# A change to a kernel

A Trainium2 kernel in raw Bass. Each change is traced through the code before it is run; then its result is given, and at the end why.

## The inputs

From the reference program:

~~~python
kernel_name = 'mk_gnn_ffn_d2_gnn_r8_9b8248'
~~~

The reference program's inputs, by name, type and shape:

~~~text
x: float32 [6250, 256]
src: int32 [100000]
dst: int32 [100000]
edge_attr_128: float32 [100000, 128]
L0_gnn_W: float32 [256, 8, 32]
L0_gnn_att_src: float32 [8, 32]
L0_gnn_att_dst: float32 [8, 32]
L0_gnn_bias: float32 [256]
L0_ffn_gamma: float32 [256]
L0_ffn_beta: float32 [256]
L0_ffn_Wr: float32 [256, 8]
L0_ffn_br: float32 [8]
L0_ffn_W1: float32 [8, 256, 512]
L0_ffn_b1: float32 [8, 512]
L0_ffn_W2: float32 [8, 512, 256]
L0_ffn_b2: float32 [8, 256]
L1_gnn_W_edge: float32 [128, 256]
L1_gnn_b_edge: float32 [256]
L1_gnn_W1: float32 [256, 256]
L1_gnn_b1: float32 [256]
L1_gnn_W2: float32 [256, 256]
L1_gnn_b2: float32 [256]
L1_gnn_eps: float32 []
L1_gnn_gamma: float32 [256]
L1_gnn_beta: float32 [256]
L1_ffn_router_w1: float32 [256, 128]
L1_ffn_router_b1: float32 [128]
L1_ffn_router_w2: float32 [128, 6]
L1_ffn_router_b2: float32 [6]
L1_ffn_expert_w1: float32 [6, 256, 256]
L1_ffn_expert_b1: float32 [6, 256]
L1_ffn_expert_w2: float32 [6, 256, 256]
L1_ffn_expert_b2: float32 [6, 256]
L1_ffn_expert_w3: float32 [6, 256, 256]
L1_ffn_expert_b3: float32 [6, 256]
~~~

## The kernel

This version passes the check below. Parts that the changes do not touch are left out, as marked.

~~~python
import concourse.bass as bass
from concourse import mybir
from contextlib import ExitStack
fp32 = mybir.dt.float32
bf16 = mybir.dt.bfloat16
i32 = mybir.dt.int32
u32 = mybir.dt.uint32
ALU = mybir.AluOpType
ACT = mybir.ActivationFunctionType
AX = mybir.AxisListType
P = 128
N = 6250
D = 256
KD = D // P
E = 100000
HEADS = 8
HD = D // HEADS
# ... lines 18 to 24 left out
CB = 8
# ... lines 26 to 34 left out
HC = CB // 2
# ... lines 36 to 41 left out
RT = 7
# ... lines 43 to 45 left out
HW = HD + 1
MSG = HEADS * HW
SC = 2 * CB
# ... lines 49 to 67 left out
    mem.used = []
# ... lines 69 to 74 left out
    before = eng.snap(further + body)
# ... lines 76 to 78 left out
def phase_load(nc, mem, a):
    with ExitStack() as ctx:
        sem = lambda n: new_semaphore(nc, mem, ctx, n)
        zeroed, made, loaded = sem("ld_zeroed"), sem("ld_made"), sem("ld_loaded")
        block = ctx.enter_context(nc.Block())
        @block.gpsimd
        def _(pool):
            pool.memset(mem.ident[:, :], 1.0).then_inc(made, 1)
            pool.wait_ge(made, 1)
            pool.affine_select(out=mem.ident[:, :], in_=mem.ident[:, :], compare_op=ALU.is_equal, fill=0.0,
                               base=0, pattern=[[-1, P]], channel_multiplier=1).then_inc(made, 1)
            pool.memset(mem.perm[:, :, :], 1.0).then_inc(made, 1)
            pool.wait_ge(made, 3)
            for w, (base, sign) in enumerate(((1, -1), (-P, 1))):
                pool.affine_select(out=mem.perm[:, w, 0:P].rearrange("p (h c) -> p h c", c=SC),
                                   in_=mem.perm[:, w, 0:P].rearrange("p (h c) -> p h c", c=SC),
                                   compare_op=ALU.is_equal, fill=0.0, base=base, pattern=[[sign * SC, HEADS], [sign, SC]],
                                   channel_multiplier=1).then_inc(made, 1)
                pool.affine_select(out=mem.perm[:, w, P:VW], in_=mem.perm[:, w, P:VW],
                                   compare_op=ALU.is_equal, fill=0.0, base=-(SC - 1) * (1 - w), pattern=[[-SC, HEADS]],
                                   channel_multiplier=1).then_inc(made, 1)
            pool.wait_ge(made, 7)
            pool.memset(mem.perm[:, :, 0:P].rearrange("p w (h c) -> p w h c", c=SC)[:, :, :, 0], 0.0).then_inc(made, 1)
            pool.iota(mem.iota_row[:, :], pattern=[[1, P]], base=0, channel_multiplier=0,
                      allow_small_or_imprecise_dtypes=True).then_inc(made, 1)
            pool.iota(mem.node_id[:, :], pattern=[[P, NT]], base=0, channel_multiplier=1,
                      allow_small_or_imprecise_dtypes=True).then_inc(made, 1)
            pool.iota(mem.neg_base[:, :], pattern=[[-P, NT]], base=0, channel_multiplier=0,
                      allow_small_or_imprecise_dtypes=True).then_inc(made, 1)
            pool.wait_ge(made, 11)
# ... lines 109 to 121 left out
def phase_edges(nc, mem, a):
    with ExitStack() as ctx:
        sb = lambda n, s, d=fp32: ctx.enter_context(nc.sbuf_tensor(n, s, d))
        sem = lambda n: new_semaphore(nc, mem, ctx, n)
# ... lines 126 to 162 left out
        def _(sp):
# ... lines 164 to 166 left out
            for raw, e in ((raw_src, a["src"]), (raw_dst, a["dst"])):
# ... lines 168 to 171 left out
                sp.dma_start(raw[rows:rows + 1, CQ - 1, 0:E % P],
                             e[whole + rows * P:E].unsqueeze(0)).then_inc(loaded, 16)
            sp.dma_start(raw_next[:, 0:CQ - 1, :],
                         a["dst"][1:whole + 1].rearrange("(q p e) -> p q e", p=P, e=P)).then_inc(loaded, 16)
            sp.dma_start(raw_next[0:rows, CQ - 1, :],
                         a["dst"][whole + 1:whole + 1 + rows * P].rearrange("(p e) -> p e", e=P)).then_inc(loaded, 16)
            sp.dma_start(raw_next[rows:rows + 1, CQ - 1, 0:E % P - 1],
                         a["dst"][whole + 1 + rows * P:E].unsqueeze(0)).then_inc(loaded, 16)
            sp.wait_ge(step, 6)
            sp.dma_start(mem.reset_flat[0:1].unsqueeze(0), first_reset[:, :]).then_inc(stored, 16)
# ... lines 182 to 190 left out
            sp.dma_start(flat[:, :, :], mem.range_flat[:, :].unsqueeze(0)).then_inc(back, 16)
# ... lines 192 to 198 left out
            sp.dma_start(mem.flags[:, :, :].rearrange("o k w -> o (k w)"),
                         mem.flags_flat[:, :].rearrange("k w -> (k w)").unsqueeze(0)).then_inc(flags_in, 16)
        @block.vector
        def _(dve):
# ... lines 203 to 212 left out
            nc.vector.tensor_scalar(real_min[:, :, :], dstf[:, :, :], 0.0, float(NT * P), ALU.is_lt, ALU.mult).then_inc(step, 1)
# ... lines 214 to 223 left out
            nc.vector.tensor_tensor(falls[:, :, :], falls[:, :, :], real_next[:, :, :], ALU.mult).then_inc(next_step, 1)
            nc.vector.tensor_scalar(reset[:, :, :], reset[:, :, :], -BIG, None, ALU.mult).then_inc(step, 1)
# ... lines 226 to 230 left out
            nc.vector.tensor_scalar(mem.general_steps[:, :], unsorted[:, :], float(NB), None, ALU.mult).then_inc(next_step, 1)
# ... lines 232 to 240 left out
            for src, dst in ((srcf, mem.src_idx), (dstf, mem.dst_e)):
                for q in range(CQ):
# ... lines 243 to 245 left out
                    nc.vector.tensor_copy(dst[:, q * P:q * P + w], ps[:, n_tr % 2, 0:w]).then_inc(ev, 1)
# ... lines 247 to 264 left out
            nc.vector.tensor_scalar(in_order[:, :], unsorted[:, :], -1.0, 1.0, ALU.mult, ALU.add).then_inc(ends_step, 1)
# ... lines 266 to 270 left out
            for h in range(2):
                at = slice(h * HEADS // 2, (h + 1) * HEADS // 2)
                nc.vector.tensor_copy(chain[:, 0, at, 1:SC], any_end[:, 0, 0:SC - 1].unsqueeze(1)
                                      .to_broadcast([NS, HEADS // 2, SC - 1])).then_inc(ends_step, 1)
                nc.vector.tensor_copy(chain[:, 1, at, 1:SC], any_end[:, 1, SC - 1:0:-1].unsqueeze(1)
                                      .to_broadcast([NS, HEADS // 2, SC - 1])).then_inc(ends_step, 1)
# ... lines 277 to 279 left out
            nc.vector.tensor_scalar(mem.flags[:, :, 2], mem.flags[:, :, 2], in_order[:, 0:1], None, ALU.mult).then_inc(ends_step, 1)
# ... lines 281 to 297 left out
def layernorm_stats(nc, mem, name, src, first=None):
    with ExitStack() as ctx:
        sb = lambda n, s: ctx.enter_context(nc.sbuf_tensor(f"{name}_{n}", s, fp32))
        sem = lambda n: new_semaphore(nc, mem, ctx, f"{name}_{n}")
# ... lines 302 to 309 left out
        def _(dve):
# ... lines 311 to 319 left out
            nc.vector.tensor_scalar(mem.mean[:, :], total[:, :], 0.5, None, ALU.mult).then_inc(step, 1)
            nc.vector.scalar_tensor_tensor(diff[:, :], diff[:, :], 0.25, diff[:, :],
                                           op0=ALU.mult, op1=ALU.mult).then_inc(step, 1)
            dve.wait_ge(step, NT + 5)
            nc.vector.scalar_tensor_tensor(var[:, :], m2[:, :], 1.0 / D, diff[:, :],
                                           op0=ALU.mult, op1=ALU.add).then_inc(step, 1)
# ... lines 326 to 334 left out
def phase_project(nc, mem, a):
    WN = MSG + HEADS
    with ExitStack() as ctx:
        sb = lambda n, s: ctx.enter_context(nc.sbuf_tensor(f"pj_{n}", s, fp32))
        sem = lambda n: new_semaphore(nc, mem, ctx, f"pj_{n}")
        W = sb("W", [P, KD, WN])
        Wh = lambda k: W[:, k, 0:MSG].rearrange("p (h w) -> p h w", w=HW)
# ... lines 342 to 346 left out
        ps_t = ctx.enter_context(nc.psum_tensor("pj_pst", [P, KD, GN], fp32))
        ps_h = ctx.enter_context(nc.psum_tensor("pj_psh", [P, 2, 512], fp32))
# ... lines 349 to 364 left out
        def _(sp):
            for k in range(KD):
                sp.dma_start(Wh(k)[:, :, 0:HD], a["L0_gnn_W"][k * P:(k + 1) * P, :, :]).then_inc(w_in, 16)
            for w, n in enumerate(("L0_gnn_att_src", "L0_gnn_att_dst")):
                sp.dma_start(att[:, w, :], a[n].rearrange("h d -> (h d)").partition_broadcast(P)).then_inc(w_in, 16)
            def store(g, s, i, nt):
                sp.wait_ge(a_taken, g * GT + nt)
                rows = mem.h_table[bass.ds(g * GN, nt * P), :] if not isinstance(g, int) else \
# ... lines 373 to 380 left out
        def _(dve):
            dve.wait_ge(w_in, 64)
            for k in range(KD):
                for w in range(2):
                    nc.vector.tensor_tensor(prod[:, k, w, :].rearrange("p (h d) -> p h d", d=HD), Wh(k)[:, :, 0:HD],
                                            att[:, w, :].rearrange("p (h d) -> p h d", d=HD), ALU.mult).then_inc(prods, 1)
            dve.wait_ge(prods, 2 * KD)
            for k in range(KD):
                for w, of in enumerate((Wh(k)[:, :, HD], W[:, k, MSG:WN])):
                    nc.vector.tensor_reduce(of, prod[:, k, w, :].rearrange("p (h d) -> p h d", d=HD),
                                            AX.X, ALU.add).then_inc(w_ready, 1)
            def apply(g, s, i, nt):
                dve.wait_ge(tr_done, g + 1)
                for j in range(nt):
                    t = g * GT + j
                    nc.vector.tensor_scalar(xs[:, s, j, :], tile_at(mem.X, t), col(mem.mean, t), col(mem.rstd, t),
                                            ALU.subtract, ALU.mult).then_inc(xs_ready, 1)
            def take(g, s, i, nt):
                for j in range(nt):
                    t = g * GT + j
                    dve.wait_ge(h_taken, t + 3)
                    nc.vector.tensor_copy(tile_at(mem.a_node, t)[:, 0:HEADS],
                                          hs[:, s, j, 0:MSG].rearrange("p (h w) -> p h w", w=HW)[:, :, HD])
# ... lines 404 to 426 left out
        def _(act):
            act.sem_inc(h_taken, 2)
            act.sem_inc(hs_free, 2)
            def group(g, s, i, nt):
                act.wait_ge(tr_done, g + 3)
                ins = nc.scalar.activation(xT[:, :, 0:nt * P], ps_t[:, :, 0:nt * P], ACT.Copy)
                ins.then_inc(xt_ready, 1)
                act.wait_ge(hs_free, g + 1)
                for j in range(nt):
                    t = g * GT + j
                    act.wait_ge(h_done, t + 1)
                    nc.scalar.activation(hs[:, s, j, :], ps_h[:, j % 2, 0:WN], ACT.Copy).then_inc(h_taken, 1)
            groups(act, group)
def tile_at(tensor, t, w=None):
    if isinstance(t, int):
# ... lines 442 to 444 left out
def col(tensor, t):
    return tensor[:, t:t + 1] if isinstance(t, int) else tensor[:, bass.ds(t, 1)]
# ... lines 447 to 454 left out
def cols(tensor, at, n):
    return tensor[:, at:at + n] if isinstance(at, int) else tensor[:, bass.ds(at, n)]
def chunks(tensor, at, n):
    return tensor[:, at:at + n, :] if isinstance(at, int) else tensor[:, bass.ds(at, n), :]
def last_plus(n, b):
    return not isinstance(b, int) or b + n < NB
def phase_node_scores(nc, mem):
    with ExitStack() as ctx:
        sb = lambda n, s, d=fp32: ctx.enter_context(nc.sbuf_tensor(f"ns_{n}", s, d))
        sem = lambda n: new_semaphore(nc, mem, ctx, f"ns_{n}")
# ... lines 465 to 475 left out
        ps = ctx.enter_context(nc.psum_tensor("ns_ps", [P, 2 * 512], fp32))
        ps_e = ctx.enter_context(nc.psum_tensor("ns_pse", [P, 512], fp32))
        ps_n = ctx.enter_context(nc.psum_tensor("ns_psn", [P, 512], fp32))
# ... lines 479 to 491 left out
        def _(dve):
            nc.vector.memset(best_src[:, :, :], -BIG).then_inc(start, 1)
            dve.wait_ge(start, 1)
            def body(b):
                first, count, before = pairs_loop(dve, mem, b)
                for j in range(CB):
                    c = b * CB + j
                    nc.vector.tensor_copy(ends[:, 0, :], cols(mem.src_idx, c, 1).to_broadcast([P, P])).then_inc(ends_ready, 1)
                    nc.vector.tensor_copy(ends[:, 1, :], cols(mem.dst_e, c, 1).to_broadcast([P, P])).then_inc(ends_ready, 1)
# ... lines 501 to 511 left out
                    nc.vector.tensor_copy(spread[:, :, :], a_src[:, :].unsqueeze(2).to_broadcast([P, HEADS, P]))\
# ... lines 513 to 515 left out
                    with dve.Fori(0, count) as r:
                        q, t = before * CB + count * j + r, tile_of(first, r)
# ... lines 518 to 521 left out
                        nc.vector.tensor_scalar(outside[:, :], inside[:, :], BIG, -BIG, ALU.mult, ALU.add).then_inc(step, 1)
                        dve.wait_ge(step, q * STEPS + 2)
                        nc.vector.tensor_tensor(cand[:, :, :], rows[:, :, :],
                                                outside[:, :].unsqueeze(1).to_broadcast([P, HEADS, P]), ALU.add).then_inc(step, 1)
# ... lines 526 to 535 left out
            nc.vector.scalar_tensor_tensor(limit, limit, NEG_SLOPE, limit, op0=ALU.mult, op1=ALU.max).then_inc(split, 1)
            dve.wait_ge(split, 3)
            left = both[:, :, :]
            for k in range(PARTS):
                part = mem.parts[:, :, k * 2 * HEADS:(k + 1) * 2 * HEADS]
                nc.vector.tensor_copy(part, left).then_inc(split, 1)
                dve.wait_ge(split, 2 * k + 4)
                if k < PARTS - 1:
                    nc.vector.tensor_tensor(rest[:, k, :, :], left, part, ALU.subtract).then_inc(split, 1)
# ... lines 545 to 547 left out
        def _(pe):
            def body(b):
                for j in range(CB):
                    c = b * CB + j
# ... lines 552 to 564 left out
def phase_attention(nc, mem, acc):
    LEAD = 3
    with ExitStack() as ctx:
        sb = lambda n, s, d=fp32: ctx.enter_context(nc.sbuf_tensor(f"at_{n}", s, d))
        sem = lambda n: new_semaphore(nc, mem, ctx, f"at_{n}")
        msg = mem.room[:, :].rearrange("p (s c f) -> p s c f", s=SLOTS, c=SC)
        member = [sb(f"member{k}", [P, CB, P]) for k in range(3)]
        member_t = sb("member_t", [P, RING_T * EB], bf16)
        dst_row = sb("dst_row", [P, 2, EB])
        zeros = sb("zeros", [P, CB * PT], bf16)
# ... lines 575 to 577 left out
        score, shift, above = sb("score", [P, HEADS, SC]), sb("shift", [P, HEADS, SC]), sb("above", [P, HEADS, SC])
        run_f, run_b, run_to, run_max = (sb(n, [P, P]) for n in ("run_f", "run_b", "run_to", "run_max"))
        carry_row, carry_col = sb("carry_row", [1, 2, HEADS, SC]), sb("carry_col", [P, 2])
        bound = sb("bound", [1, 2, HEADS])
        early, fall, scale, scale_1 = (sb(n, [1, HEADS]) for n in ("early", "fall", "scale", "scale_1"))
        ps_a = ctx.enter_context(nc.psum_tensor("at_ps", [P, 3, 512], fp32))
# ... lines 584 to 590 stand in the diff
        shifted, weighted, msg_done = sem("shifted"), sem("weighted"), sem("msg_done")
        scale_in, scale_ready, scale_spread, rescaled = sem("scale_in"), sem("scale_ready"), sem("scale_spread"), sem("rescaled")
        first_ready, first_read, first_summed, first_out = \
            sem("first_ready"), sem("first_read"), sem("first_summed"), sem("first_out")
        more_ready, more_read, more_summed, more_out = sem("more_ready"), sem("more_read"), sem("more_summed"), sem("more_out")
        slot_read = sem("slot_read")
        landed = [gather_semaphore(nc, mem, "at_landed" + str(s)) for s in range(SLOTS)]
        reset_in = [sem(f"reset_in{s}") for s in range(2)]
        chain_in = [sem(f"chain_in{s}") for s in range(2)]
        dst_in = [sem(f"dst_in{s}") for s in range(2)]
# ... lines 601 to 606 stand in the diff
        def heads_first(tile, h0):
            return tile[:, :, h0:h0 + HEADS].rearrange("p c h -> p h c")
        def weight_col(s):
            return msg[:, s, :, :].rearrange("p c (h w) -> p h c w", w=HW)[:, :, :, HD]
        def steps(eng, do):
            rounds = (NS - LEAD - 1) // SLOTS
# ... lines 613 to 619 left out
        def has(n, k):
            return not isinstance(k, int) or k + n < NS
# ... lines 622 to 626 left out
        def _(sp):
            for k in range(NS):
# ... lines 629 to 641 left out
                sp.dma_start(chain_reset[:, k % 2, :], mem.chain_flat[k, :].unsqueeze(0)).then_inc(chain_in[k % 2], 16)
# ... lines 643 to 652 left out
                        .then_inc(landed[s], 16)
        @block.vector
        def _(dve):
            dve.sem_inc(spread, RING_T)
            dve.sem_inc(first_read, 2)
# ... lines 658 to 666 stand in the diff
            def mark_t(k, s, i):
                for p in range(2):
                    b = 2 * k + p
                    first, count, before = pairs_loop(dve, mem, b)
                    with dve.Fori(0, count) as r:
# ... lines 672 to 676 left out
            def take_spread(k, s):
                for p in range(2):
                    ins = nc.vector.tensor_reduce(of_dst[:, s % 2, p * CB:(p + 1) * CB, :],
                                                  ps_s[:, p, 0:CB * PT].rearrange("p (c k h) -> p c h k", c=CB, k=PARTS),
                                                  AX.X, ALU.add)
                ins.then_inc(taken, 1)
            def scores(k, s, i):
                dve.wait_ge(landed[s], 16 * SC * (i + 1))
                dve.wait_ge(taken, k + 1)
                if not isinstance(k, int) or k > 0:
# ... lines 687 to 690 left out
                nc.vector.scalar_tensor_tensor(score[:, :, :], score[:, :, :], NEG_SLOPE, score[:, :, :],
                                               op0=ALU.mult, op1=ALU.max).then_inc(scored, 1)
# ... lines 693 to 705 left out
            def flag(k, w):
                return mem.flags[0:1, k, w:w + 1] if isinstance(k, int) else \
                    mem.flags[0:1, bass.ds(k, 1), w:w + 1].rearrange("o k w -> o (k w)")
            def carry_over(k, s, i):
# ... lines 710 to 715 left out
                nc.vector.tensor_scalar(fall[:, :], fall[:, :], 0.0, flag(k, 2), ALU.min, ALU.mult).then_inc(chained, 1)
                nc.vector.scalar_tensor_tensor(bound[:, 0, :], carry_row[:, 0, :, SC - 1], flag(k, 0), edge_of[0],
                                               op0=ALU.add, op1=ALU.max).then_inc(chained, 1)
            def scan_edges(k, s, i):
                dve.wait_ge(carry_in, k + 1)
                nc.vector.tensor_tensor_scan(run_to[:, :], resets[:, s % 2, 0, :], turn, carry_col[:, 0:1],
                                             ALU.add, ALU.max).then_inc(scanned, 1)
                dve.wait_ge(scanned, 4 * k + 3)
                nc.vector.tensor_tensor_scan(run_max[:, ::-1], resets[:, s % 2, 1, ::-1], run_to[:, ::-1], carry_col[:, 1:2],
                                             ALU.add, ALU.max).then_inc(scanned, 1)
            def shift_scores(k, s, i):
                dve.wait_ge(turned_back, k + 1)
                nc.vector.tensor_tensor(above[:, :, :], turn_back.rearrange("p (h c) -> p h c", c=SC),
                                        heads_first(of_dst[:, s % 2, :, :], HEADS), ALU.max).then_inc(shifted, 1)
                dve.wait_ge(shifted, 2 * k + 1)
                nc.vector.tensor_tensor(shift[:, :, :], score[:, :, :], above[:, :, :], ALU.subtract).then_inc(shifted, 1)
            def scale_less_one(k):
                dve.wait_ge(scale_in, k + 1)
                nc.vector.tensor_scalar(scale_1[:, :], scale[:, :], 1.0, None, ALU.subtract).then_inc(scale_ready, 1)
# ... lines 735 to 755 stand in the diff
                with dve.If(count > 1):
                    with dve.Fori(1, count) as r:
                        dve.wait_ge(more_read, further + r)
                        mark(member[2], 2 * k + p, tile_of(first, r)).then_inc(more_ready, 1)
            for k in range(2):
# ... lines 761 to 772 left out
            def body(k, s, i):
# ... lines 774 to 776 left out
                pairs0 = mark_first(k, 0)
# ... lines 778 to 782 left out
                pairs1 = mark_first(k, 1)
                weigh(k, s, 1)
                if has(1, k):
                    scan_step(*nxt)
                    carry_over(*nxt)
                rescale(k, pairs0)
                weigh(k, s, 2)
# ... lines 790 to 800 stand in the diff
        @block.tensor
        def _(pe):
            pe.wait_ge(made, 2)
            def spread_scores(k, s, i, free=None):
                for p in range(2):
                    b = 2 * k + p
                    if p == 0:
                        pe.wait_ge(taken, k)
                    ins = nc.tensor.matmul(ps_s[:, p, 0:CB * PT], zeros[:, 0:P], zeros[:, :],
# ... lines 810 to 813 left out
                    with pe.Fori(0, count) as r:
                        q, t = before + r, tile_of(first, r)
                        pe.wait_ge(marked, q + 1)
                        for j in range(CB):
# ... lines 818 to 823 left out
            def cross_chunks(k):
                pe.wait_ge(scanned, 4 * k + 2)
                nc.tensor.matmul(ps_c[0:1, 0:VW], run_f[:, P - 1:P], mem.perm[:, 0, :], start=True, stop=False, skip_group_check=True)
                nc.tensor.matmul(ps_c[0:1, VW:2 * VW], run_b[:, 0:1], mem.perm[:, 1, :], start=True, stop=False, skip_group_check=True)
                heads = ps_c[0:1, 0:2 * VW].rearrange("p (w v) -> p w v", v=VW)[:, :, 0:P]\
# ... lines 829 to 834 left out
                    ins = nc.tensor.matmul(ps_t[:, 2 * P + w:2 * P + w + 1], carry_row[:, w, :, :].rearrange("p h c -> p (h c)"),
                                           mem.ones[0:1, 0:1], start=True, stop=True)
                ins.then_inc(carried, 1)
            def turn_max(k):
                pe.wait_ge(scanned, 4 * k + 4)
                nc.tensor.transpose(turn_back, run_max[:, :], mem.ident[:, :]).then_inc(turned_back, 1)
# ... lines 841 to 847 stand in the diff
                    ins = nc.tensor.matmul(ps_a[:, which, 0:MSG], member[which][:, j, :], msg[:, s, c, :], start=(j == 0), stop=False)
                return ins
            def first_half(k, s, p, half):
# ... lines 851 to 856 stand in the diff
                    ins.then_inc(first_read, 1)
            def add_so_far(which, t):
                return nc.tensor.matmul(ps_a[:, which, 0:MSG], mem.ident[:, :], tile_at(acc, t), start=False, stop=True)
            def further_tiles(k, s, p, pairs):
                first, count, _, further = pairs
                with pe.If(count > 1):
# ... lines 863 to 876 left out
            def body(k, s, i):
                if has(1, k):
                    turn_scores(k + 1)
                pairs0 = body_pairs(pe, mem, 2 * k)
                pairs1 = body_pairs(pe, mem, 2 * k + 1)
# ... lines 882 to 889 left out
                add_so_far(0, pairs0[0]).then_inc(first_summed, 1)
# ... lines 891 to 895 left out
                add_so_far(1, pairs1[0]).then_inc(first_summed, 1)
                further_tiles(k, s, 0, pairs0)
                further_tiles(k, s, 1, pairs1)
                if has(LEAD, k):
                    spread_scores(*later(LEAD, k, s, i), slot_read)
# ... lines 901 to 906 stand in the diff
                act.wait_ge(carried, k + 1)
                nc.scalar.activation(carry_col[:, :], ps_t[:, 2 * P:2 * P + 2], ACT.Copy).then_inc(carry_in, 1)
            def scale_of(k):
                act.wait_ge(chained, CHAINED * k + 5)
# ... lines 911 to 916 stand in the diff
                nc.scalar.activation(tile_at(acc, t), ps_a[:, p, 0:MSG], ACT.Copy).then_inc(first_out, 1)
            def copy_further(k, pairs):
                first, count, _, further = pairs
                with act.If(count > 1):
                    with act.Fori(1, count) as r:
                        act.wait_ge(more_summed, further + r)
                        nc.scalar.activation(tile_at(acc, tile_of(first, r)), ps_a[:, 2, 0:MSG], ACT.Copy).then_inc(more_out, 1)
# ... lines 924 to 926 left out
            def body(k, s, i):
                pairs0 = body_pairs(act, mem, 2 * k)
                pairs1 = body_pairs(act, mem, 2 * k + 1)
# ... lines 930 to 932 left out
                copy_first(k, 0, pairs0[0])
                if has(1, k):
                    weights(k + 1, (s + 1) % SLOTS)
                copy_first(k, 1, pairs1[0])
                copy_further(k, pairs0)
                copy_further(k, pairs1)
            steps(act, body)
def phase_attention_out(nc, mem, a, acc):
    TC = 7
    with ExitStack() as ctx:
        sb = lambda n, s: ctx.enter_context(nc.sbuf_tensor(f"ao_{n}", s, fp32))
        sem = lambda n: new_semaphore(nc, mem, ctx, f"ao_{n}")
# ... lines 945 to 950 left out
        heads = acc[:, :, :].rearrange("p t (h w) -> p t h w", w=HW)
# ... lines 952 to 963 left out
        def _(dve):
            nc.vector.memset(mem.X[:, FULL_T, :], 0.0).then_inc(tail_zero, 1)
            nc.vector.tensor_scalar(den[:, :, :], heads[:, :, :, HD], 1e-16, None, ALU.add).then_inc(step, 1)
# ... lines 967 to 970 left out
            def scale(n):
                t = n * TC
                nc.vector.tensor_tensor(msg[:, n % 2, :, :].rearrange("p t (h d) -> p t h d", d=HD),
                                        heads[:, t:t + TC, :, 0:HD],
                                        den[:, t:t + TC, :].unsqueeze(3).to_broadcast([P, TC, HEADS, HD]),
                                        ALU.mult).then_inc(scaled, 1)
            scale(0)
            for n in range(NT // TC):
                t = n * TC
                part = msg[:, n % 2, :, :]
                dve.wait_ge(scaled, n + 1)
                nc.vector.tensor_tensor(part, part, bias[:, :].unsqueeze(1).to_broadcast([P, TC, D]), ALU.add).then_inc(biased, 1)
# ... lines 983 to 990 left out
                nc.vector.scalar_tensor_tensor(mem.X[:, t:t + TC, :], part, 0.0, mem.X[:, t:t + TC, :],
                                               op0=ALU.max, op1=ALU.add).then_inc(done, 1)
            dve.wait_ge(done, NT // TC)
def phase_normalize(nc, mem, name, src, dst, bias_ap=None, table=None):
    UN = 7
    with ExitStack() as ctx:
        sb = lambda n, s: ctx.enter_context(nc.sbuf_tensor(f"{name}_{n}", s, fp32))
        sem = lambda n: new_semaphore(nc, mem, ctx, f"{name}_{n}")
# ... lines 999 to 1003 left out
        if table is not None:
            @block.sync
            def _(sp):
                sp.dma_start(bias[:, :], bias_ap.partition_broadcast(P)).then_inc(bias_in, 16)
                for t in range(0, NT, UN):
                    sp.wait_ge(done, NT + t + UN)
                    sp.dma_start(table[t * P:(t + UN) * P, :].rearrange("(t p) f -> p t f", p=P),
                                 dst[:, t:t + UN, 0:D]).then_inc(stored, 16)
                sp.wait_ge(stored, 16 * (NT // UN))
        @block.vector
        def _(dve):
            with dve.Fori(0, NT // UN) as i:
                for j in range(UN):
                    t = i * UN + j
                    nc.vector.tensor_scalar(tile_at(dst, t, D), tile_at(src, t), col(mem.mean, t), col(mem.rstd, t),
                                            ALU.subtract, ALU.mult).then_inc(done, 1)
            dve.wait_ge(done, NT)
            if table is not None:
                dve.wait_ge(bias_in, 16)
                with dve.Fori(0, NT // UN) as i:
                    for j in range(UN):
                        t = i * UN + j
                        nc.vector.tensor_tensor(tile_at(dst, t, D), tile_at(dst, t, D), bias[:, :], ALU.add).then_inc(done, 1)
# ... lines 1027 to 1029 left out
def phase_route(nc, mem, a, m, src):
    NE, BUFS = m.experts, 3
    with ExitStack() as ctx:
        sb = lambda n, s, d=fp32: ctx.enter_context(nc.sbuf_tensor(f"{m.name}r_{n}", s, d))
        pb = lambda n, s: ctx.enter_context(nc.psum_tensor(f"{m.name}r_{n}", s, fp32))
        sem = lambda n: new_semaphore(nc, mem, ctx, f"{m.name}r_{n}")
# ... lines 1036 to 1041 left out
        part = lambda n: sb(n, [P, RT, NE])
        L, L2, same, cand, at, number, region = (part(n) for n in ("L", "L2", "same", "cand", "at", "number", "region"))
        hot = [part(f"hot{w}") for w in range(2)]
# ... lines 1045 to 1048 left out
        before = sb("before", [P, P])
# ... lines 1050 to 1057 left out
        ps_c = pb("psc", [P, 512])
        w_in, made, xs_ready, tr_done, xt_ready = sem("w_in"), sem("made"), sem("xs_ready"), sem("tr_done"), sem("xt_ready")
# ... lines 1060 to 1068 left out
        def _(sp):
            sp.dma_start(br[:, :], a[m.router_bias].unsqueeze(0)).then_inc(w_in, 16)
            if m.router_hidden:
                sp.dma_start(wr1[:, :, :], a["L1_ffn_router_w1"].rearrange("(k p) h -> p k h", p=P)).then_inc(w_in, 16)
                sp.dma_start(br1[:, :], a["L1_ffn_router_b1"].unsqueeze(1), allow_slow_non_contiguous=True).then_inc(w_in, 16)
# ... lines 1074 to 1087 left out
        def _(pool):
            pool.iota(number[:, :, :], pattern=[[0, RT], [1, NE]], base=-NE, channel_multiplier=0,
                      allow_small_or_imprecise_dtypes=True).then_inc(made, 1)
            pool.iota(region[:, :, :], pattern=[[0, RT], [REGION, NE]], base=0, channel_multiplier=0,
                      allow_small_or_imprecise_dtypes=True).then_inc(made, 1)
            pool.memset(before[:, :], 1.0).then_inc(made, 1)
            pool.memset(keep[:, :, :], 1.0).then_inc(made, 1)
            pool.wait_ge(made, 4)
            pool.affine_select(out=before[:, :], in_=before[:, :], compare_op=ALU.is_ge, fill=0.0,
                               base=-1, pattern=[[1, P]], channel_multiplier=-1).then_inc(made, 1)
            pool.memset(keep[:, :, 0], 0.0).then_inc(made, 1)
            pool.memset(chosen[:, :, :], 0.0).then_inc(made, 1)
            pool.memset(pad[:, :, :], 0.0).then_inc(made, 1)
            pool.iota(pad_id[:, :], pattern=[[2, GT]], base=2 * NT * P, channel_multiplier=2 * GT,
                      allow_small_or_imprecise_dtypes=True).then_inc(made, 1)
            pool.wait_ge(made, 9)
            pool.tensor_copy(pad[:, :, D], pad_id[:, :]).then_inc(made, 1)
# ... lines 1105 to 1115 left out
        def _(dve):
# ... lines 1117 to 1122 left out
            wide = lambda of: of.unsqueeze(2).to_broadcast([P, RT, NE])
            def apply(n):
# ... lines 1125 to 1127 left out
                for j in range(RT):
                    t = n * RT + j
                    v.tensor_scalar(xs[:, s, j, 0:D], tile_at(src, t, D), col(mem.mean, t), col(mem.rstd, t),
                                    ALU.subtract, ALU.mult).then_inc(xs_ready, 1)
            def choose(n):
# ... lines 1133 to 1137 left out
                if m.router_hidden:
# ... lines 1139 to 1143 left out
                    chain(v.tensor_tensor(L[:, :, :], L[:, :, :], wide(total[:, :]), ALU.mult))
                for w, of in enumerate((L, L2)):
                    chain(v.tensor_reduce(top[w][:, tiles], of[:, :, :], AX.X, ALU.max))
                    chain(v.tensor_tensor(same[:, :, :], of[:, :, :], wide(top[w][:, tiles]), ALU.is_equal))
                    chain(v.tensor_tensor(cand[:, :, :], same[:, :, :], number[:, :, :], ALU.mult))
                    chain(v.tensor_reduce(low[:, :], cand[:, :, :], AX.X, ALU.min))
                    chain(v.tensor_tensor(hot[w][:, :, :], number[:, :, :], wide(low[:, :]), ALU.is_equal))
                    if w == 0:
                        v.tensor_scalar(xs[:, n % BUFS, :, D], mem.node_id[:, tiles], 2.0, None, ALU.mult)
                        v.tensor_scalar(xs[:, n % BUFS, :, D + 1], low[:, :], float(NE), None, ALU.add)
                        chain(v.scalar_tensor_tensor(L2[:, :, :], hot[0][:, :, :], -BIG, L[:, :, :], op0=ALU.mult, op1=ALU.add))
                chain(v.tensor_tensor(chosen[:, :, 1:RT + 1].rearrange("p e t -> p t e"), hot[0][:, :, :], hot[1][:, :, :], ALU.add))
                v.tensor_tensor_scan(so_far[:, :, :].rearrange("p e t -> p (e t)"), keep[:, :, :].rearrange("p e t -> p (e t)"),
                                     chosen[:, :, :].rearrange("p e t -> p (e t)"), 0.0, ALU.mult, ALU.add).then_inc(sel_ready, 1)
            def place(n):
                dve.wait_ge(counted, n + 1)
                v.tensor_copy(chosen[:, :, 0], so_far[:, :, RT])
                chain(v.tensor_tensor(at[:, :, :], ps_c[:, 0:RT * NE].rearrange("p (t e) -> p t e", e=NE), region[:, :, :], ALU.add))
# ... lines 1162 to 1168 left out
            dve.wait_ge(made, 10)
# ... lines 1170 to 1192 left out
        def _(pe):
# ... lines 1194 to 1228 left out
            for n, h, u, t0, nt in halves:
# ... lines 1230 to 1232 left out
                if h == 0 and n >= 1:
                    if n == 1:
                        pe.wait_ge(made, 10)
# ... lines 1236 to 1238 left out
        def _(act):
            act.wait_ge(w_in, 16 * m.router_loads)
            for n, h, u, t0, nt in halves:
                act.wait_ge(tr_done, u + 1)
                feature_major(nc, m, xT[:, u % 2, :, :], ps_t[:, u % 2, :, :], nt * P).then_inc(xt_ready, 1)
                if m.router_hidden:
                    act.wait_ge(rh_done, u + 1)
                    nc.scalar.activation(rh[:, u % 2, 0:nt * P], ps_rh[:, 0:nt * P], ACT.Relu, bias=br1[:, 0:1]).then_inc(rh_ready, 1)
                    if h == 0 and n >= 1:
                        act.wait_ge(raised, n)
                        nc.scalar.activation(L[:, :, :], L[:, :, :], ACT.Exp).then_inc(softened, 1)
            if m.router_hidden:
                act.wait_ge(raised, NR)
                nc.scalar.activation(L[:, :, :], L[:, :, :], ACT.Exp).then_inc(softened, 1)
            act.wait_ge(exp_in, 1)
            nc.scalar.activation(ex[:, :], diff[:, :], ACT.Exp).then_inc(exp_done, 1)
# ... lines 1255 to 1261 left out
def phase_experts(nc, mem, a, m):
    NE, LAYERS = m.experts, len(m.weights)
# ... lines 1264 to 1266 left out
    with ExitStack() as ctx:
        sb = lambda n, s, d=fp32: ctx.enter_context(nc.sbuf_tensor(f"{m.name}e_{n}", s, d))
        pb = lambda n, s: ctx.enter_context(nc.psum_tensor(f"{m.name}e_{n}", s, fp32))
        sem = lambda n: new_semaphore(nc, mem, ctx, f"{m.name}e_{n}")
# ... lines 1271 to 1378 left out
        def _(act):
# ... lines 1380 to 1387 left out
            for l in range(hiddens):
                nc.scalar.activation(B[l][:, :, :].rearrange("p e b -> p (e b)"), ps_t[:, 0, l * NE * HB:(l + 1) * NE * HB],
                                     ACT.Copy).then_inc(b_ready, 1)
            act.wait_ge(b_ready, hiddens)
            def turned(g):
                act.wait_ge(tr_done, g + 1)
                feature_major(nc, m, xT, ps_t, GN).then_inc(xt_ready, 1)
                act.wait_ge(dest_ready, g if isinstance(g, int) and g > 0 else (g if not isinstance(g, int) else 1))
# ... lines 1396 to 1408 left out
def phase_combine(nc, mem, m, out=None):
# ... lines 1410 to 1413 left out
        sem = lambda n: new_semaphore(nc, mem, ctx, f"{m.name}c_{n}")
# ... lines 1415 to 1453 left out
def sparse_moe(nc, mem, a, m, src, out=None):
# ... lines 1455 to 1464 left out
def phase_edge_messages(nc, mem, a, acc):
    RING = 4
    with ExitStack() as ctx:
        sb = lambda n, s, d=fp32: ctx.enter_context(nc.sbuf_tensor(f"em_{n}", s, d))
        pb = lambda n, s: ctx.enter_context(nc.psum_tensor(f"em_{n}", s, fp32))
        sem = lambda n: new_semaphore(nc, mem, ctx, f"em_{n}")
# ... lines 1471 to 1474 left out
        member = [sb(f"member{k}", [P, CB, P]) for k in range(3)]
# ... lines 1476 to 1524 left out
        def _(dve):
# ... lines 1526 to 1533 left out
            def mark_first(b, s):
                first, _, _ = pairs_loop(dve, mem, b)
                mark(member[s % 2], b, first).then_inc(first_ready, 1)
            def add(b, s, i):
                dve.wait_ge(landed[s], 16 * CB * (i + 1))
                for h in range(2):
                    half = slice(h * HC, (h + 1) * HC)
# ... lines 1541 to 1549 left out
            mark(member[0], 0, first).then_inc(first_ready, 1)
            add(0, 0, 0)
            def body(b, s, i):
                first, count, before, further = body_pairs(dve, mem, b)
                with dve.If(count > 1):
                    with dve.Fori(1, count) as r:
                        dve.wait_ge(summed, before + r + is_further(r))
                        mark(member[2], b, tile_of(first, r)).then_inc(more_ready, 1)
# ... lines 1558 to 1564 left out
        def _(pe):
# ... lines 1566 to 1586 left out
            def products(bank, marks, s, b):
                for j in range(CB):
                    if bank == 0 and j % HC == 0:
                        pe.wait_ge(relu_done, 2 * b + (j // HC + 1))
# ... lines 1591 to 1600 left out
            def body(b, s, i):
# ... lines 1602 to 1608 left out
                products(0, member[s % 2], s, b).then_inc(summed, 1)
                with pe.If(count > 1):
                    with pe.Fori(1, count) as r:
                        pe.wait_ge(more_ready, further + r)
                        pe.wait_ge(acc_done, before + r + is_further(r))
                        products(1, member[2], s, b).then_inc(summed, 1)
            batches(pe, body)
        @block.scalar
        def _(act):
# ... lines 1618 to 1626 left out
            def body(b, s, i):
                for h in range(2):
                    half = slice(h * HC, (h + 1) * HC)
                    act.wait_ge(add_done, 2 * b + (h + 1))
                    nc.scalar.activation(msg[:, s, half, :], msg[:, s, half, :], ACT.Relu).then_inc(relu_done, 1)
# ... lines 1632 to 1634 left out
def phase_node_mlp(nc, mem, a, acc):
    LN_ = (N - NG * GN)
    with ExitStack() as ctx:
        sb = lambda n, s, d=fp32: ctx.enter_context(nc.sbuf_tensor(f"ml_{n}", s, d))
        pb = lambda n, s: ctx.enter_context(nc.psum_tensor(f"ml_{n}", s, fp32))
        sem = lambda n: new_semaphore(nc, mem, ctx, f"ml_{n}")
# ... lines 1641 to 1650 left out
        scale, shift, std = sb("scale", [P, KD]), sb("shift", [P, KD]), sb("std", [P, KD])
# ... lines 1652 to 1669 left out
        def _(dve):
# ... lines 1671 to 1674 left out
            def group(g, nt):
                dve.wait_ge(tr_done, g + 1)
                for j in range(nt):
                    t = g * GT + j
                    s = j % 2
                    nc.vector.tensor_scalar(xn[:, s, :], tile_at(mem.X, t), col(mem.mean, t), col(mem.rstd, t),
                                            ALU.subtract, ALU.mult).then_inc(xn_done, 1)
                    dve.wait_ge(xn_done, t + 1)
                    nc.vector.scalar_tensor_tensor(hs[:, j, :], xn[:, s, :], eps1[:, 0:1], tile_at(acc, t, D),
                                                   op0=ALU.mult, op1=ALU.add).then_inc(hs_ready, 1)
# ... lines 1685 to 1698 left out
            nc.vector.tensor_scalar(shift[:, :], mv[:, :, 1], EPS, None, ALU.add).then_inc(step, 1)
# ... lines 1700 to 1702 left out
            nc.vector.tensor_tensor(scale[:, :], scale[:, :], vecs[:, 2, :], ALU.mult).then_inc(step, 1)
            dve.wait_ge(step, 6)
            nc.vector.tensor_tensor(shift[:, :], mv[:, :, 0], scale[:, :], ALU.mult).then_inc(step, 1)
            dve.wait_ge(step, 7)
            nc.vector.tensor_tensor(shift[:, :], vecs[:, 3, :], shift[:, :], ALU.subtract).then_inc(scaled, 1)
# ... lines 1708 to 1746 left out
        def _(act):
            act.wait_ge(w_in, 16 * 7)
            def group(g, nt):
                w = nt * P
                act.wait_ge(tr_done, g + 2)
                nc.scalar.activation(hT[:, :, 0:w], ps_t[:, :, 0:w], ACT.Copy).then_inc(ht_ready, 1)
# ... lines 1753 to 1765 left out
            nc.scalar.activation(std[:, :], shift[:, :], ACT.Sqrt).then_inc(rooted, 1)
# ... lines 1767 to 1775 left out
def build(nc, a, out):
    mem = Mem()
    mem.NBP = CQ * BQ
    top = ExitStack()
    with top:
        sb = lambda n, s, d=fp32: top.enter_context(nc.sbuf_tensor(n, s, d))
        mem.x_sorted = nc.dram_tensor("x_sorted", [8 * REGION, XW], fp32, kind="Internal").ap()
        mem.y_table = nc.dram_tensor("y_table", [2 * NT * P + 2 * GN, D], fp32, kind="Internal").ap()
        mem.tick = top.enter_context(nc.semaphore("tick"))
        mem.rooted = top.enter_context(nc.semaphore("rooted"))
        mem.roots = 0
        mem.used, mem.top = [], top
        dr = lambda n, s, d=fp32: nc.dram_tensor(n, s, d, kind="Internal").ap()
        mem.dst_flat, mem.reset_flat = dr("dst_flat", [NCH * P]), dr("reset_flat", [NCH * P + 1])
        mem.chain_flat, mem.flags_flat = dr("chain_flat", [NS, 2 * P]), dr("flags_flat", [NS, 3])
        mem.range_flat = dr("range_flat", [2, mem.NBP], i32)
        mem.h_table, mem.xn_table = dr("h_table", [NT * P, MSG]), dr("xn_table", [NT * P, D])
        mem.ident = sb("ident", [P, P])
        mem.perm = sb("perm", [P, 2, VW])
        mem.flags = sb("flags", [1, NS, 3])
        mem.iota_row = sb("iota_row", [P, P])
        mem.node_id = sb("node_id", [P, NT])
        mem.neg_base = sb("neg_base", [P, NT])
        mem.ones = sb("ones", [P, P])
        mem.zeros = sb("zeros", [P, P])
        mem.src_idx = sb("src_idx", [P, NCH], i32)
        mem.dst_e = sb("dst_e", [P, NCH])
        mem.general_steps = sb("general_steps", [1, 1], i32)
        mem.ranges = sb("ranges", [1, mem.NBP], i32)
        mem.mean, mem.rstd = sb("mean", [P, NT]), sb("rstd", [P, NT])
        mem.room = sb("room", [P, SLOTS * SC * MSG])
        mem.X = mem.room[:, 0:NT * D].rearrange("p (t f) -> p t f", f=D)
        mem.spare = mem.room[:, NT * D:]
        acc = mem.acc = sb("acc", [P, NT, MSG])
        with ExitStack() as inner:
            mem.parts = inner.enter_context(nc.sbuf_tensor("parts", [P, NT, PT], bf16))
# ... lines 1812 to 1866 left out
~~~

## The check

Each version is built for the chip and then run in the instruction-level simulator with its race detector on. The run must end, and the outputs must be finite and agree with the reference within bounds. A version can fail by a data race, a semaphore race, a deadlock, NaN or inf, wrong values, a read of memory that it has not written, or a refusal by the build. The simulator fills memory that was never written with NaN and refuses most reads of bytes that still belong to an earlier tile.

## Change 1, to the kernel above

~~~diff
--- before.py
+++ after.py
@@ -584,7 +584,7 @@
         ps_s = ctx.enter_context(nc.psum_tensor("at_pss", [P, 2, 512], fp32))
         ps_t = ctx.enter_context(nc.psum_tensor("at_pst", [P, 512], fp32))
         ps_c = ctx.enter_context(nc.psum_tensor("at_psc", [P, 512], fp32))
-        ps_r = ctx.enter_context(nc.psum_tensor("at_psr", [P, 512], fp32))
+        ps_w = ctx.enter_context(nc.psum_tensor("at_psw", [P, 512], fp32))
         made, marked, spread, taken = sem("made"), sem("marked"), sem("spread"), sem("taken")
         scored, turned, scanned, crossed = sem("scored"), sem("turned"), sem("scanned"), sem("crossed")
         chained, carried, carry_in, turned_back = sem("chained"), sem("carried"), sem("carry_in"), sem("turned_back")
@@ -601,6 +601,9 @@
         CHAINED = 6
         turn = ps_t[:, 0:P]
         turn_back = ps_t[:, P:2 * P]
+        scale_of_tile = ps_c[:, 3 * P:3 * P + HEADS]
+        weight = ps_w[:, 0:P].rearrange("p (c h) -> p c h", h=HEADS)
+        iota_row = ps_w[:, P:2 * P]
         cross = [ps_c[0:1, w * VW:w * VW + P] for w in range(2)]
         edge_of = [ps_c[0:1, w * VW + P:(w + 1) * VW] for w in range(2)]
         block = ctx.enter_context(nc.Block())
@@ -658,9 +661,9 @@
             dve.sem_inc(more_read, 1)
             nc.vector.memset(zeros[:, :], 0.0).then_inc(made, 1)
             nc.vector.memset(bound[:, :, :], -BIG).then_inc(made, 1)
-            dve.wait_ge(made, 2)
+            dve.wait_ge(made, 3)
             def mark(dst, b, t):
-                return nc.vector.scalar_tensor_tensor(dst[:, :, :], mem.iota_row[:, :].unsqueeze(1).to_broadcast([P, CB, P]),
+                return nc.vector.scalar_tensor_tensor(dst[:, :, :], iota_row.unsqueeze(1).to_broadcast([P, CB, P]),
                                                       col(mem.neg_base, t),
                                                       cols(mem.dst_e, b * CB, CB).unsqueeze(2).to_broadcast([P, CB, P]),
                                                       op0=ALU.subtract, op1=ALU.is_equal)
@@ -735,21 +738,22 @@
             def mark_first(k, p):
                 b = 2 * k + p
                 pairs = body_pairs(dve, mem, b)
+                dve.wait_ge(weighted, 2 * k + 1)
                 dve.wait_ge(first_read, b + 1)
                 mark(member[p], b, pairs[0]).then_inc(first_ready, 1)
                 return pairs
             def weigh(k, s, quarter):
-                dve.wait_ge(weighted, k + 1)
                 part = msg[:, s, quarter * HC:(quarter + 1) * HC, :].rearrange("p c (h w) -> p (c h) w", w=HW)
+                by = weight[:, quarter * HC:(quarter + 1) * HC, :].rearrange("p c h -> p (c h)")
                 nc.vector.tensor_tensor(part[:, :, 0:HD], part[:, :, 0:HD],
-                                        part[:, :, HD:HW].to_broadcast([P, HC * HEADS, HD]), ALU.mult).then_inc(msg_done, 1)
+                                        by.unsqueeze(2).to_broadcast([P, HC * HEADS, HD]), ALU.mult).then_inc(msg_done, 1)
             def rescale(k, pairs):
                 first, _, _, further = pairs
                 dve.wait_ge(scale_spread, k + 1)
                 dve.wait_ge(first_out, 2 * k + 2)
                 dve.wait_ge(more_out, further + 1)
                 of_tile = tile_at(acc, first).rearrange("p (h w) -> p h w", w=HW)
-                nc.vector.scalar_tensor_tensor(of_tile, ps_r[:, 0:HEADS].unsqueeze(2).to_broadcast([P, HEADS, HW]), 1.0, of_tile,
+                nc.vector.scalar_tensor_tensor(of_tile, scale_of_tile.unsqueeze(2).to_broadcast([P, HEADS, HW]), 1.0, of_tile,
                                                op0=ALU.add, op1=ALU.mult).then_inc(rescaled, 1)
             def mark_further(k, p, pairs):
                 first, count, _, further = pairs
@@ -790,11 +794,11 @@
                 if has(1, k):
                     scan_edges(*nxt)
                 weigh(k, s, 3)
+                mark_further(k, 0, pairs0)
+                mark_further(k, 1, pairs1)
                 if has(1, k):
                     shift_scores(*nxt)
                     scale_less_one(k + 1)
-                mark_further(k, 0, pairs0)
-                mark_further(k, 1, pairs1)
                 if has(LEAD, k):
                     mark_t(*later(LEAD, k, s, i))
             steps(dve, body)
@@ -841,7 +845,7 @@
             def spread_scale(k):
                 pe.wait_ge(scale_ready, k + 1)
                 pe.wait_ge(first_ready, 2 * k + 1)
-                nc.tensor.matmul(ps_r[:, 0:HEADS], member[0][0:1, 0, :], scale_1[:, :], start=True, stop=True).then_inc(scale_spread, 1)
+                nc.tensor.matmul(scale_of_tile, member[0][0:1, 0, :], scale_1[:, :], start=True, stop=True).then_inc(scale_spread, 1)
             def products(which, k, s, p, half):
                 for j in range(half * HC, (half + 1) * HC):
                     c = p * CB + j
@@ -851,6 +855,8 @@
                 if half == 0:
                     pe.wait_ge(first_ready, 2 * k + p + 1)
                     pe.wait_ge(first_out, 2 * k + p + 1)
+                if p == 0 and half == 0:
+                    pe.wait_ge(weighted, 2 * k + 2)
                 pe.wait_ge(msg_done, 4 * k + 2 * p + half + 1)
                 ins = products(p, k, s, p, half)
                 if half == 1:
@@ -901,6 +907,7 @@
             steps(pe, body)
         @block.scalar
         def _(act):
+            nc.scalar.activation(iota_row, mem.iota_row[:, :], ACT.Copy).then_inc(made, 1)
             act.sem_inc(first_out, 2)
             act.sem_inc(more_out, 1)
             def take_carry(k):
@@ -911,6 +918,7 @@
                 nc.scalar.activation(scale[:, :], fall[:, :], ACT.Exp).then_inc(scale_in, 1)
             def weights(k, s):
                 act.wait_ge(shifted, 2 * k + 2)
+                nc.scalar.activation(weight.rearrange("p c h -> p h c"), shift[:, :, :], ACT.Exp).then_inc(weighted, 1)
                 nc.scalar.activation(weight_col(s), shift[:, :, :], ACT.Exp).then_inc(weighted, 1)
             def copy_first(k, p, t):
                 act.wait_ge(first_summed, 2 * k + p + 1)
~~~

### Trace

1. The hunks, in order.
 - H1: PSUM tensor `ps_r` goes and `ps_w` [P, 512] comes; one 2 KiB bank for one.
 - H2: new views. `scale_of_tile` is `ps_c` columns 384 to 391, `weight` is `ps_w` columns 0 to 127 as (c h), and `iota_row` is `ps_w` columns 128 to 255.
 - H3: DVE waits `made` 3 instead of 2, and `mark` reads the PSUM iota.
 - H4: `mark_first` waits `weighted` 2k+1. `weigh` drops its wait and multiplies by `weight`. `rescale` reads `scale_of_tile`.
 - H5: `mark_further` moves ahead of `shift_scores` and `scale_less_one`.
 - H6: `spread_scale` writes `ps_c`.
 - H7: PE waits `weighted` 2k+2 in `first_half(p=0, half=0)`.
 - H8: ACT copies the iota into `ps_w` and increments `made`.
 - H9: ACT writes the exponentials twice, with two increments of `weighted`.

2. Shapes. SC = 2·CB = 16 and HEADS = 8, so `weight` has 128 fp32 columns, exactly 0:P. VW is P + HEADS = 136, since `edge_of` runs from P to VW over HEADS values. The two cross regions end at 272, and 384:392 lies past them and inside 512. `weight[:, quarter*HC:(quarter+1)*HC, :]` has HC = 4 chunks of 8 heads, 32 entries, which matches `HC * HEADS`. Bank use is unchanged.

3. Operands. `weigh` has one SBUF and one PSUM tensor input. `mark` reads the iota in PSUM and `dst_e` in SBUF. `rescale` reads one PSUM tensor and `acc`. The Trainium skill's PSUM page allows VectorE at most one tensor input from PSUM, and each of these has one. ACT writes fp32 into PSUM, a 4-byte dtype, so both new activations are legal. DVE writes nothing to `ps_w`.

4. `weighted` counts. `weights(0)` gives 1 after the PSUM write and 2 after the column write. Body 0 on DVE waits 1 in both `mark_first` calls. For k = 20 the PSUM write brings the count to 41, and the waits are 2·20+1 = 41 on DVE and 42 on PE. For k = 48 they are 97 and 98. All increments come from ACT, so each value names one instruction. Does PE still see column HD ready, now that `weigh` does not imply it? `pe.wait_ge(weighted, 2 * k + 2)` stands before the body's first product, and the later products follow it on PE. That closes it.

5. Are the `ps_w` bytes free when ACT overwrites them? `weights(k+1)` waits `shifted` 2k+4, the second increment of `shift_scores(k+1)`. Ahead of that on DVE, in body k, are now both `mark_first` calls, all four `weigh` calls and both `mark_further` calls. The next read, `mark_first(k+1, 0)`, waits 2(k+1)+1. Marks and weighs therefore sit between two ACT writes, bank conflicts included. `mark_t` runs after `shift_scores`, and its inner lines are left out. It fills `member_t`, and `dst_row` suggests a comparison without the row iota, but this is not shown.

6. Could DVE's write of columns 0:HD meet ACT's write of column HD in one slot? After count 2k+1, `weigh(k, s, 0)` may run beside the second activation. Their elements are disjoint: `part[:, :, 0:HD]` against `[:, :, :, HD]`. No byte is shared, so this is no race.

7. `ps_c` is now shared. `start=True` in `spread_scale` clears written-bits over the bank but keeps data, and the cross matmuls do the same to `scale_of_tile` without altering its values. `spread_scale(k)` waits `first_ready` 2k+1, so DVE has passed `carry_over(k)` and `rescale(k-1)`. `rescale(k)` follows `carry_over(k+1)` on DVE. Can `spread_scale(k)` write while `carry_over(k+1)` reads the bank? That depends on its place relative to `cross_chunks(k+1)` in PE's body, within the omitted lines. If it is issued first, the `crossed` handoff covers it. Undecided on the printed lines.

8. H5 for a cycle. ACT's body runs `copy_first(k,0)`, `weights(k+1)`, `copy_first(k,1)`, then `copy_further`. `weights(k+1)` now waits on a DVE instruction behind all of `mark_further(k, *)`. Initial credits are `more_read` 1 and `more_out` 1. The first further mark uses the first credit. The second needs one PE read, reachable without a further copy if the omitted PE wait uses the `more_out` credit. A third would need PE's second product, whose bank is freed by `copy_further`, stuck behind `weights(k+1)`: a cycle. So three further tiles in one body would be dangerous.

9. How many occur? 100000 edges over 6250 nodes is about 16 per node, so a batch of 1024 edges spans about 64 nodes when destinations are sorted, and a tile holds 128. The count per batch is then 1 or 2, and a body has at most about two further tiles. With unsorted destinations it would be near 49 and the kernel would hang. The input generator's order is not shown. The segmented scan and `in_order` flag point to a kernel built around sorted edges, so the hang is only possible.

10. `made`. Before the change, DVE alone incremented it twice. Now there are three increments from two engines: `memset(zeros)...then_inc(made, 1)` and `memset(bound)...then_inc(made, 1)` on DVE, and `nc.scalar.activation(iota_row, ...).then_inc(made, 1)` on ACT. DVE's wait became 3, the total, so all must have come. PE's line stands unchanged: `pe.wait_ge(made, 2)`.

11. Which increments can meet that wait? ACT's is its first printed instruction and has no wait on DVE. DVE's memsets have none on ACT. The value 2 can therefore be zeros plus bound, or zeros plus iota. Is `zeros` written either way? The skill's PSUM page calls VectorE's queue strict FIFO, so its memset comes first in both cases, and `spread_scores` reads sound data. `bound` is covered later through `scanned`, which DVE reaches only after `made` 3. The data is safe, yet the wait is met by different sets of increments from two unordered engines. That is exactly the semaphore race the check names, and it does not depend on the edge values.

12. Initialisation order otherwise. `iota_row` in PSUM is written before any `mark` through `dve.wait_ge(made, 3)`, and `mem.iota_row` was filled in `phase_load`. No unwritten read appears here.

13. Ranking. The ambiguous `pe.wait_ge(made, 2)` is at the start of the phase and holds for every input, so it is met first. The hang of step 8 needs three further tiles in one body. The `ps_c` question hangs on omitted lines. The forecast is a semaphore race on `made`; the doubt is whether the detector reports a wait whose data is safe either way.

Verdict before the run: it fails with a semaphore race (chance of passing: 30 in 100).

### Result

The version failed with a semaphore race.

~~~text
SemaphoreRace: PE (I-7876) waits for semaphore $144 at_made >= 2, which can be met by Activation (I-11064) (incremented it to 1), DVE (I-5580) (incremented it to 2) and also by DVE (I-5580) (incremented it to 2), DVE (I-5581) (incremented it to 3): on hardware the wait may pass after either.
~~~

## Trying a fix

Steps 10 and 11 found it: at_made now gets I-11064 from Activation beside I-5580 and I-5581 from DVE, while PE's wait I-7876 is still `pe.wait_ge(made, 2)`. The wait has to name the full count, 3, as DVE's own wait already does.

~~~diff
--- before.py
+++ after.py
@@ -805,5 +805,5 @@
         @block.tensor
         def _(pe):
-            pe.wait_ge(made, 2)
+            pe.wait_ge(made, 3)
             def spread_scores(k, s, i, free=None):
                 for p in range(2):
~~~

The two memsets and the iota copy are the only printed increments of `made` in this phase, so 3 can be met in one way, and none of the three waits for PE. No deadlock follows. What remains is what the first stop may have hidden: the shared bank `ps_c` between `spread_scale(k)` and `carry_over(k + 1)`, whose order on PE is left out, and `mark_further` ahead of `shift_scores`. A pass is likelier than not. Chance of passing: 82 in 100.

The patched version passed the check.

The pass confirms that the full total of 3 ends the race and that the wait does not deadlock; the patched version was not run on a chip. The patch cures the fault and keeps every hunk of the change. PE's first spread matmuls can no longer start before the `bound` memset and the iota copy are done. A separate semaphore for the iota copy would be another mend, with PE's 2 left as the memsets' total.

## Why change 1 failed

A wait for at least a count is sound when its threshold names one set of increments, or when each increment it did not count is ordered after the wait or after those it counted. The message states the failing case: the wait may pass after either. In the passing kernel 2 was the total of the two DVE memsets, the printed increments, so it named one state.

A chip run would likely not be harmed by this wait, since the `zeros` memset is in every set that reaches 2.

The trace in hindsight. Steps 10 and 11 decided it and hold: three increments against a wait for 2.

Steps 5 and 6 checked `ps_w` and the message slot but left out `shift`, which both activations in `weights` read and `shift_scores` overwrites. `weigh` used to wait for the column write, and DVE's new wait for 2k+1 in `mark_first` counts only the first activation of `weights(k)`. The patched version adds no wait there and passes. Likely the second read is ordered through `take_carry(k+1)`, which ACT would issue after `weights(k)` and for which `scan_edges(k+1)` waits; its call is in left-out lines.

Step 7 rested on omitted lines and step 9 on a guess about edge order. The patched version keeps both the `ps_c` sharing and the moved `mark_further`, so neither fails on the test's inputs; whether any body there has three further tiles is not shown.

To carry over. When a second engine starts to increment an existing semaphore, find every wait on it in all engines and check that each threshold still names one set of increments, or that each increment it does not count is ordered after the wait or after those it counts; raising one wait to the new total can leave the others ambiguous.
